# A change to a kernel

A Trainium2 kernel in Tile for eight cores. Each change is traced through the code before it is run; then its result is given, and at the end why.

## The reference

~~~python
import numpy as np
import jax
import jax.numpy as jnp
def _softmax(x, axis=-1):
    return jax.nn.softmax(x, axis=axis)
def _gelu(x):
    return jax.nn.gelu(x, approximate=True)
def _silu(x):
    return jax.nn.silu(x)
def _sigmoid(x):
    return jax.nn.sigmoid(x)
def _layernorm(x, axis=-1, eps=1e-05):
    m = jnp.mean(x, axis=axis, keepdims=True)
    v = jnp.var(x, axis=axis, keepdims=True)
    return (x - m) / jnp.sqrt(v + eps)
def _scatter_add(tgt, idx, src, axis=0):
    return tgt.at[idx].add(src)
def _segment_sum(src, seg, n):
    return jax.ops.segment_sum(src, seg, n)
kernel_name = 'mk_sandwich_d1_jaxref_r2_cc0a2e'
def setup_float32(seed: int=0):
    np.random.seed(seed)
    _w = jnp.asarray
    def _L0_attn_setup():
        import jax, jax.numpy as jnp
        import numpy as np
        B, S, D = (8, 1024, 512)
        key = jax.random.key(0)
        x = jax.random.normal(key, (B, S, D), dtype=jnp.float32)
        return {'x': x}
    _L0_attn_in = _L0_attn_setup()
    def _L0_ffn_setup():
        import jax, jax.numpy as jnp
        import numpy as np
        NUM_EXPERTS = 8
        TOP_K = 2
        D_MODEL = 512
        EXPERT_CAP = 256
        B, S = (4, 1024)
        key = jax.random.key(0)
        ks = jax.random.split(key, 4)
        scale = 1.0 / np.sqrt(D_MODEL)
        x = jax.random.normal(ks[0], (B, S, D_MODEL), dtype=jnp.float32)
        gate_w = jax.random.normal(ks[1], (D_MODEL, NUM_EXPERTS), dtype=jnp.float32) * scale
        w1 = jax.random.normal(ks[2], (NUM_EXPERTS, D_MODEL, EXPERT_CAP), dtype=jnp.float32) * scale
        b1 = jnp.zeros((NUM_EXPERTS, EXPERT_CAP), dtype=jnp.float32)
        w2 = jax.random.normal(ks[3], (NUM_EXPERTS, EXPERT_CAP, D_MODEL), dtype=jnp.float32) * (1.0 / np.sqrt(EXPERT_CAP))
        b2 = jnp.zeros((NUM_EXPERTS, D_MODEL), dtype=jnp.float32)
        return {'x': x, 'gate_w': gate_w, 'w1': w1, 'b1': b1, 'w2': w2, 'b2': b2}
    _L0_ffn_in = _L0_ffn_setup()
    _d = {'L0_attn_x': _L0_attn_in['x'], 'L0_ffn_gate_w': _L0_ffn_in['gate_w'], 'L0_ffn_w1': _L0_ffn_in['w1'], 'L0_ffn_b1': _L0_ffn_in['b1'], 'L0_ffn_w2': _L0_ffn_in['w2'], 'L0_ffn_b2': _L0_ffn_in['b2']}
    _x0 = _d['L0_attn_x']
    _d['L0_attn_x'] = jax.random.normal(jax.random.fold_in(jax.random.key(0), 1), (8, 1024, 512), dtype=_x0.dtype)
    del _x0
    return _d
def reference_float32(L0_attn_x, L0_ffn_gate_w, L0_ffn_w1, L0_ffn_b1, L0_ffn_w2, L0_ffn_b2):
    def _L0_attn_ref(x):
        import jax, jax.numpy as jnp
        import numpy as np
        B, S, D = (8, 1024, 512)
        scores = jnp.einsum('bid,bjd->bij', x, x)
        attn = jax.nn.softmax(scores, axis=1)
        context = jnp.einsum('bij,bjd->bid', attn, x)
        return context
    def _L0_ffn_ref(x, gate_w, w1, b1, w2, b2):
        import jax, jax.numpy as jnp
        import numpy as np
        NUM_EXPERTS = 8
        TOP_K = 2
        D_MODEL = 512
        EXPERT_CAP = 256
        B, S = (4, 1024)
        Bx, Sx, D = x.shape
        xt = x.reshape(-1, D)
        gates = jax.nn.softmax(xt @ gate_w, axis=-1)
        topk_g, topk_i = jax.lax.top_k(gates, TOP_K)
        tok_w = topk_g.sum(axis=-1)
        sel = (topk_i[:, :, None] == jnp.arange(NUM_EXPERTS)[None, None, :]).any(axis=1)
        h = jax.nn.gelu(jnp.einsum('nd,edh->enh', xt, w1) + b1[:, None, :], approximate=False)
        y = jnp.einsum('enh,ehd->end', h, w2) + b2[:, None, :]
        out = jnp.einsum('end,ne,n->nd', y, sel.astype(x.dtype), tok_w)
        return out.reshape(Bx, Sx, D)
    x = L0_attn_x
    x = x + _layernorm(_L0_attn_ref(_layernorm(x, axis=-1)), axis=-1)
    x = x + _layernorm(_L0_ffn_ref(_layernorm(x, axis=-1), L0_ffn_gate_w, L0_ffn_w1, L0_ffn_b1, L0_ffn_w2, L0_ffn_b2), axis=-1)
    return x
_drawn_inputs = setup_float32
def setup_float32(seed=0):
    import zlib
    import numpy as np
    out = dict(_drawn_inputs(seed))
    spreads = {'L0_ffn_b1': (0.0, 0.1), 'L0_ffn_b2': (0.0, 0.1)}
    factors = {}
    for name, (base, spread) in spreads.items():
        noise = np.random.default_rng([zlib.crc32(name.encode()), seed]).standard_normal(out[name].shape)
        drawn = base * np.exp(spread * noise) if base else spread * noise
        out[name] = jnp.asarray(drawn.astype(out[name].dtype))
    for name, factor in factors.items():
        out[name] = (out[name] * factor).astype(out[name].dtype)
    return out
def setup_inputs():
    return {k: jnp.asarray(v).astype(jnp.bfloat16) for k, v in setup_float32(0).items()}
def reference(**inputs):
    out = reference_float32(**{k: v.astype(jnp.float32) for k, v in inputs.items()})
    return jax.tree.map(lambda v: v.astype(jnp.bfloat16), out)
~~~

## The kernel

This version passes the check below.

~~~python
import contextlib
import concourse.bass as bass
from concourse import mybir
from concourse.libnrt import (
    PhysicalAddress,
    get_dma_mask_from_physical,
    logical_to_physical_core_id,
)
from concourse.masks import make_identity
ACT = mybir.ActivationFunctionType
ALU = mybir.AluOpType
AX = mybir.AxisListType
ET = mybir.EngineType
BF = mybir.dt.bfloat16
F32 = mybir.dt.float32
I32 = mybir.dt.int32
U32 = mybir.dt.uint32
EPS = 1e-5
NE = 8
D = 512
NT = 8
LIMIT = 128
def input_shard_spec():
    return {"L0_attn_x": (("core_a", "core_b", "hbm"), None, None)}
def kernel(tc, ins, outs):
    nc = tc.nc
    x, gw = ins["L0_attn_x"], ins["L0_ffn_gate_w"]
    w1, b1, w2, b2 = ins["L0_ffn_w1"], ins["L0_ffn_b1"], ins["L0_ffn_w2"], ins["L0_ffn_b2"]
    out = outs[0]
    V, A, G, T, S = nc.vector, nc.scalar, nc.gpsimd, nc.tensor, nc.sync
    groups = [[0, 1], [2, 3, 4], [5, 6, 7]]
    onchip = (0, 2)
    group_of = {i: n for n, g in enumerate(groups) for i in g}
    with (
        tc.tile_pool(name="const", bufs=1) as cp,
        tc.tile_pool(name="big", bufs=1) as bp,
        tc.tile_pool(name="work", bufs=3) as wp,
        tc.tile_pool(name="small", bufs=4) as sp,
        tc.tile_pool(name="dram", bufs=1, space=bass.MemoryType.DRAM) as dp,
        tc.psum_pool(name="ps1", bufs=1) as ps1,
        contextlib.ExitStack() as pools,
    ):
        recv = bp.tile([128, 7, NT, D], BF, name="recv")
        xs = bp.tile([128, NT, D], BF, name="xs")
        gws = cp.tile([128, 4, NE], BF, name="gws")
        b1s = cp.tile([128, NE, 2], BF, name="b1s")
        w1s = bp.tile([128, NE * 1024], BF, name="w1s")
        w2s = bp.tile([128, NE * 1024], BF, name="w2s")
        b2B = bp.tile([128, NE * D], BF, name="b2B")
        xg = [dp.tile([NE * 512, D], BF, name=f"xg{g}") for g in range(len(groups))]
        yg = [dp.tile([NE * 512, D], BF, name=f"yg{g}") for g in range(len(groups))]
        zt = cp.tile([128, D], BF, name="zt")
        G.memset(zt[:], 0.0)
        for t in range(NT):
            S.dma_start(out=xs[:, t, :], in_=x[0, t * 128:(t + 1) * 128, :])
        with nc.allow_non_contiguous_dma("small weights"):
            S.dma_start(out=gws[:], in_=gw.rearrange("(k p) e -> p k e", p=128))
            S.dma_start(out=b1s[:], in_=b1.rearrange("e (c p) -> p e c", p=128))
        x1 = bp.tile([128, NT, D], F32, name="x1")
        xT = x1[:, 0:4].rearrange("p a b -> p (a b)").bitcast(BF).rearrange("p (k t) -> p k t", k=4)
        for h in range(2):
            S.dma_start_transpose(out=xT[:, :, h * 512:(h + 1) * 512], in_=x[0, h * 512:(h + 1) * 512, :])
        def zero(g):
            S.dma_start(out=xg[g][0:1024, :].rearrange("(p r) d -> p r d", p=128),
                        in_=zt[:].unsqueeze(1).to_broadcast([128, 8, D]))
        for g in range(3):
            zero(g)
        for e in range(NE):
            S.dma_start(out=w1s[:, e * 1024:(e + 1) * 1024].rearrange("p (k h) -> p k h", k=4),
                        in_=w1[e].rearrange("(k p) h -> p k h", p=128))
        for e in range(NE):
            S.dma_start(out=w2s[:, e * 1024:(e + 1) * 1024].rearrange("p (c d) -> p c d", c=2),
                        in_=w2[e].rearrange("(c p) d -> p c d", p=128))
        S.dma_start(out=b2B[:], in_=b2[:, :].flatten().partition_broadcast(128))
        A.preload_act_table_set("natural_log_exp_and_others")
        eps = cp.tile([128, 1], F32, name="eps")
        G.memset(eps[:], EPS)
        ident = cp.tile([128, 128], BF, name="ident")
        make_identity(nc, ident[:])
        neg_half = cp.tile([128, 8], F32, name="neg_half")
        G.memset(neg_half[:], -0.5)
        ones_b = cp.tile([128, 128], BF, name="ones_b")
        G.memset(ones_b[:], 1.0)
        xnT = bp.tile([128, 4, 1024], BF, name="xnT")
        P = bp.tile([128, NT, 1024], BF, name="P")
        vhi = bp.tile([128, NT, D], BF, name="vhi")
        xth = xnT[:].rearrange("p k (a b) -> p (k a) b", a=2)
        ob = vhi
        mv0 = cp.tile([128, NT, 2], F32, name="mv0")
        r0 = cp.tile([128, NT], F32, name="r0")
        nb0 = cp.tile([128, NT], F32, name="nb0")
        xG = cp.tile([128, NT, NE], F32, name="xG")
        vG = cp.tile([128, NT, 2, NE], BF, name="vG")
        banks = [ps1.tile([128, 512], F32, name=f"bank{i}") for i in range(2)]
        turns = {"t": 0, "m": 0, "s": 0, "c": 0}
        def tp_turn(bank=None):
            turns["t"] += 1
            b = bank if bank is not None else turns["t"] % 2
            o = turns["t"] // 2 % 2 * 256 if bank is None else 0
            v = banks[b][:, o:o + 256]
            return v.bitcast(BF).rearrange("p (k c) -> p k c", k=4)
        def h_turn():
            turns["m"] += 1
            o = turns["m"] // 2 % 2 * 256
            return banks[turns["m"] % 2][:, o:o + 256].rearrange("p (a b) -> p a b", b=128)
        def m_turn(n, w, bank=None):
            if bank is not None:
                turns["c"] += 1
                o = 256 + turns["c"] % 8 * 32
                return banks[bank][:, o:o + n * w].rearrange("p (a b) -> p a b", b=w)
            turns["s"] += 1
            o = turns["s"] // 2 % 8 * 64
            return banks[turns["s"] % 2][:, o:o + n * w].rearrange("p (a b) -> p a b", b=w)
        upper = cp.tile([128, 128], BF, name="upper")
        G.affine_select(upper[:], ones_b[:], pattern=[[1, 128]], compare_op=ALU.is_gt, fill=0.0,
                        base=0, channel_multiplier=-1)
        iota8 = cp.tile([128, NE], F32, name="iota8")
        G.iota(iota8[:], pattern=[[1, NE]], base=0, channel_multiplier=0,
               allow_small_or_imprecise_dtypes=True)
        row = cp.tile([128, 1], F32, name="row")
        G.iota(row[:], pattern=[[1, 1]], base=-128, channel_multiplier=1, allow_small_or_imprecise_dtypes=True)
        b1f = cp.tile([128, NE * 2], F32, name="b1f")
        G.tensor_copy(b1f[:], b1s[:].rearrange("p e c -> p (e c)"))
        def stats(mv, src):
            st = sp.tile([128, 6], F32, name="st")
            V.bn_stats(st[:], src)
            V.bn_aggr(mv, st[:])
        def stats_pair(t0):
            p2 = slice(t0, t0 + 2)
            st = [sp.tile([128, 6], F32, name="st") for _ in range(2)]
            for q in range(2):
                V.bn_stats(st[q][:], xs[:, t0 + q, :])
            for q in range(2):
                V.bn_aggr(mv0[:, t0 + q, :], st[q][:])
            ve = sp.tile([128, 2], F32, name="ve")
            A.activation(ve[:], mv0[:, p2, 1], ACT.Ln, bias=eps[:])
            A.activation(r0[:, p2], ve[:], ACT.Exp, scale=-0.5)
        def norm_pair(t0):
            p2 = slice(t0, t0 + 2)
            V.scalar_tensor_tensor(nb0[:, p2], mv0[:, p2, 0], -1.0, r0[:, p2], ALU.mult, ALU.mult)
            xn = [wp.tile([128, D], BF, name="xn") for _ in range(2)]
            V.tensor_scalar(xn[0][:], xs[:, t0, :], mv0[:, t0, 0:1], r0[:, t0:t0 + 1], ALU.subtract, ALU.mult)
            A.activation(xn[1][:], xs[:, t0 + 1, :], ACT.Identity, bias=nb0[:, t0 + 1:t0 + 2],
                         scale=r0[:, t0 + 1:t0 + 2])
            for q in range(2):
                tp = tp_turn()
                for k in range(4):
                    T.transpose(tp[:, k, :], xn[q][:, k * 128:(k + 1) * 128], ident[:])
                A.copy(xnT[:, :, (t0 + q) * 128:(t0 + q + 1) * 128], tp)
        def spin(n):
            for _ in range(n):
                T.matmul(banks[1][:], lhsT=zt[:, 0:128], rhs=zt[:], start=True, stop=True)
        scores_pool = contextlib.ExitStack()
        ps2 = scores_pool.enter_context(tc.psum_pool(name="ps2", bufs=3))
        sc = {}
        def score(j, h):
            if h == 0:
                sc[j] = ps2.tile([128, 2, 512], F32, name="s"), sp.tile([128, 2], F32, name="mh")
            s = sc[j][0]
            for k in range(4):
                T.matmul(s[:, h, :], lhsT=xnT[:, k, j * 128:(j + 1) * 128],
                         rhs=xnT[:, k, h * 512:(h + 1) * 512], start=(k == 0), stop=(k == 3))
        def score_max(j, h):
            s, mh = sc[j][:2]
            V.reduce_max(mh[:, h:h + 1], s[:, h, :], axis=AX.X, negate=True)
        def gate_of_x(j):
            xgp = m_turn(2, NE)
            for k in range(4):
                T.matmul(xgp.rearrange("p a b -> p (a b)"), lhsT=xT[:, k, j * 128:(j + 1) * 128],
                         rhs=gcb[:, k].rearrange("p a b -> p (a b)"), start=(k == 0), stop=(k == 3))
            sc[j] += (xgp,)
        def prob(j):
            s, mh, xgp = sc[j]
            nm = sp.tile([128, 1], F32, name="nm")
            V.tensor_tensor(nm[:], mh[:, 0:1], mh[:, 1:2], ALU.min)
            sm = sp.tile([128, 1], F32, name="sm")
            A.activation(P[:, j, :], s[:].rearrange("p a b -> p (a b)"), ACT.Exp, bias=nm[:], accum_out=sm[:])
            V.tensor_copy(xG[:, j, :], xgp[:, 0])
            V.tensor_tensor(xG[:, j, :], xG[:, j, :], xgp[:, 1], ALU.add)
            sc[j] = sm
        def value(j):
            sm = sc[j]
            a = sp.tile([128, 1], F32, name="a")
            V.reciprocal(a[:], sm[:])
            V.tensor_mul(a[:], a[:], r0[:, j:j + 1])
            eng = G if j < 5 else V
            eng.tensor_scalar(vhi[:, j, :], xs[:, j, :], mv0[:, j, 0:1], a[:], ALU.subtract, ALU.mult)
            vg = sp.tile([128, NE], F32, name="vg")
            V.tensor_scalar(vg[:], xG[:, j, :], a[:], None, ALU.mult)
            V.tensor_copy(vG[:, j, 0, :], vg[:])
            V.tensor_tensor(vG[:, j, 1, :], vg[:], vG[:, j, 0, :], ALU.subtract)
        gm = cp.tile([128, NE], F32, name="gm")
        gc = cp.tile([128, 4, NE], F32, name="gc")
        gcb = cp.tile([128, 4, 2, NE], BF, name="gcb")
        def gate_weights():
            gmp = m_turn(1, NE)[:, 0]
            for k in range(4):
                T.matmul(gmp, lhsT=ones_b[:], rhs=gws[:, k, :], start=(k == 0), stop=(k == 3))
            V.tensor_scalar(gm[:], gmp, 1.0 / D, None, ALU.mult)
            V.tensor_tensor(gc[:], gws[:], gm[:].unsqueeze(1).to_broadcast([128, 4, NE]), ALU.subtract)
            V.tensor_copy(gcb[:, :, 0, :], gc[:])
            V.tensor_tensor(gcb[:, :, 1, :], gc[:], gcb[:, :, 0, :], ALU.subtract)
        with tc.manual_schedule(engines={ET.PE, ET.DVE, ET.Activation}):
            spin(10)
            stats_pair(0)
            stats_pair(2)
            norm_pair(0)
            stats_pair(4)
            norm_pair(2)
            spin(2)
            stats_pair(6)
            score(0, 0)
            norm_pair(4)
            score(1, 0)
            norm_pair(6)
            score(2, 0)
            gate_weights()
            score_max(0, 0)
            score_max(1, 0)
            for j in range(NT):
                if j > 2:
                    score(j, 0)
                score(j, 1)
                gate_of_x(j)
                if j > 1:
                    score_max(j, 0)
                score_max(j, 1)
                prob(j)
                if j:
                    value(j - 1)
            value(NT - 1)
        scores_pool.close()
        ps3 = pools.enter_context(tc.psum_pool(name="ps3", bufs=5))
        banks.append(pools.enter_context(tc.psum_pool(name="ps4", bufs=1)).tile([128, 512], F32, name="bank2"))
        nmx = cp.tile([128, NT], F32, name="nmx")
        V.tensor_scalar(nmx[:], mv0[:, :, 0], -1.0, None, ALU.mult)
        tws = cp.tile([128, NT], F32, name="tws")
        ew = cp.tile([128, NT], F32, name="ew")
        xslot = cp.tile([128, NT, 2], U32, name="xslot")
        pos = cp.tile([128, NT, 2], F32, name="pos")
        idf = cp.tile([128, NT, 2], F32, name="idf")
        past = cp.tile([128, NT, 2], F32, name="past")
        yslot = cp.tile([128, NT, 2], U32, name="yslot")
        selb = cp.tile([128, NT, NE], BF, name="selb")
        val = cp.tile([128, NT, NE], BF, name="val")
        oh = cp.tile([128, NT, 2, NE], BF, name="oh")
        mxs = cp.tile([128, NT, 8], F32, name="mxs")
        r2s = cp.tile([128, NT], F32, name="r2s")
        ctx = {}
        def context_mm(i0, j_outer=False, midway=None):
            c = [ps3.tile([128, D], F32, name="c") for _ in range(2)]
            m = m_turn(2, 2 * NE)
            def gate(q):
                sl = slice((i0 + q) * 128, (i0 + q + 1) * 128)
                for j in range(NT):
                    T.matmul(m[:, q, :], lhsT=P[:, j, sl], rhs=vG[:, j].rearrange("p a b -> p (a b)"),
                             start=(j == 0), stop=(j == NT - 1))
            def main(q, j):
                sl = slice((i0 + q) * 128, (i0 + q + 1) * 128)
                T.matmul(c[q][:], lhsT=P[:, j, sl], rhs=vhi[:, j, :], start=(j == 0), stop=(j == NT - 1))
            if j_outer:
                for j in range(NT):
                    main(0, j)
                    main(1, j)
                gate(0)
                gate(1)
            else:
                for q in range(2):
                    for j in range(NT):
                        main(q, j)
                    gate(q)
                    if q == 0 and midway:
                        midway()
            ctx[i0] = [c, m, sp.tile([128, 3], F32, name="vc")[:], sp.tile([128, 2], F32, name="rc"),
                       sp.tile([128, 2], F32, name="ss"), sp.tile([128, 2], F32, name="nbc")]
        def context_v(i0, q):
            c, m, vc, r, ss, nb = ctx[i0]
            if q == 0:
                sq = wp.tile([128, D], BF, name="sq", bufs=2)
                A.activation(sq[:], c[q][:], ACT.Square, scale=D ** -0.5, accum_out=vc[:, 0:1])
            else:
                stats(vc[:, 1:3], c[q][:])
        def rsqrt(out, v, scale, pool):
            if pool:
                G.tensor_scalar(v, v, scale, EPS, ALU.mult, ALU.add)
                G.tensor_tensor(out, v, neg_half[:, 0:2], ALU.pow)
            else:
                A.activation(v, v, ACT.Ln, bias=eps[:], scale=scale)
                A.activation(out, v, ACT.Exp, scale=-0.5)
        def warm():
            wt = sp.tile([128, 1], F32, name="wt", bufs=1)
            A.activation(wt[:], neg_half[:, 0:1], ACT.Gelu)
        def context_r(i0):
            c, m, vc, r, ss, nb = ctx[i0]
            rsqrt(r[:], vc[:, 0:3:2], 1.0, i0 == 6)
            if i0 == 6:
                mS = sp.tile([128, 2, 2 * NE], F32, name="mS", bufs=1)
                A.copy(mS[:], m)
                ctx[i0][1] = mS
        def context_x(i0):
            c, m, vc, r, ss, nb = ctx[i0]
            for q in range(2):
                i = i0 + q
                V.scalar_tensor_tensor(x1[:, i, :], c[q][:], r[:, q:q + 1], xs[:, i, :], ALU.mult, ALU.add)
                sq = wp.tile([128, D], BF, name="sq", bufs=2)
                A.activation(sq[:], x1[:, i, :], ACT.Square, bias=nmx[:, i:i + 1], accum_out=ss[:, q:q + 1])
        def context_r2(i0):
            c, m, vc, r, ss, nb = ctx[i0]
            p2 = slice(i0, i0 + 2)
            r2 = r2s[:, p2]
            rsqrt(r2, ss[:], 1.0 / D, i0 >= 4)
            eng = G if i0 >= 4 else V
            eng.tensor_tensor(nb[:], nmx[:, p2], r2, ALU.mult)
        def context_n(i0, qs=(0, 1)):
            nb = ctx[i0][5]
            for q in qs:
                A.activation(xth[:, i0 + q, :], x1[:, i0 + q, :], ACT.Identity, bias=nb[:, q:q + 1],
                             scale=r2s[:, i0 + q:i0 + q + 1])
        def context_g(i0):
            c, m, vc, r, ss, nb = ctx[i0]
            p2 = slice(i0, i0 + 2)
            lg = sp.tile([128, 2, NE], F32, name="lg")
            ix = sp.tile([128, 2, 8], U32, name="ix")
            for q in range(2):
                V.scalar_tensor_tensor(lg[:, q, :], m[:, q, 0:NE], r[:, q:q + 1], xG[:, i0 + q, :], ALU.mult, ALU.add)
            for q in range(2):
                V.scalar_tensor_tensor(lg[:, q, :], m[:, q, NE:], r[:, q:q + 1], lg[:, q, :], ALU.mult, ALU.add)
            for q in range(2):
                V.max(mxs[:, i0 + q, :], lg[:, q, :])
            for q in range(2):
                V.max_index(ix[:, q, :], mxs[:, i0 + q, :], lg[:, q, :])
            V.tensor_copy(idf[:, p2], ix[:, :, 0:2])
            G.tensor_scalar(past[:, p2], idf[:, p2], 256.0, 896.0 + 128 - LIMIT, ALU.mult, ALU.add)
            o = oh[:, p2]
            V.tensor_tensor(o.rearrange("p a b e -> p (a b) e"), iota8[:].unsqueeze(1).to_broadcast([128, 4, NE]),
                            idf[:, p2].rearrange("p a b -> p (a b)").unsqueeze(2).to_broadcast([128, 4, NE]),
                            ALU.is_equal)
            V.tensor_tensor(selb[:, p2, :], o[:, :, 0, :], o[:, :, 1, :], ALU.add)
        pres = {}
        def count_before(tiles):
            pre = m_turn(len(tiles), NE, 2)
            for q, i in enumerate(tiles):
                g = groups[group_of[i]]
                T.matmul(pre[:, q, :], lhsT=upper[:], rhs=selb[:, i, :], start=True, stop=(i == g[0]))
                for u in g[:g.index(i)]:
                    T.matmul(pre[:, q, :], lhsT=ones_b[:], rhs=selb[:, u, :], start=False, stop=(u == i - 1))
            pres[tiles[0]] = pre
        def slots(tiles):
            n, i0, pre = len(tiles), tiles[0], pres.pop(tiles[0])
            pt = slice(i0, i0 + n)
            V.scalar_tensor_tensor(val[:, pt], selb[:, pt], -128.0, pre, ALU.mult, ALU.add)
            pr = sp.tile([128, 2, 2, NE], F32, name="pr")
            for k in range(2):
                V.tensor_tensor(pr[:, 0:n, k, :], oh[:, pt, k, :], pre, ALU.mult)
            V.reduce_sum(pos[:, pt].rearrange("p a b -> p (a b)"),
                         pr[:, 0:n].rearrange("p a b e -> p (a b) e"), axis=AX.X)
            far = sp.tile([128, 2, 2], F32, name="far")
            V.scalar_tensor_tensor(far[:, 0:n], pos[:, pt], float(LIMIT), past[:, pt], ALU.is_ge, ALU.mult)
            near = sp.tile([128, 2, 2], F32, name="near")
            V.scalar_tensor_tensor(near[:, 0:n], idf[:, pt], 128.0, pos[:, pt], ALU.mult, ALU.add)
            V.tensor_add(xslot[:, pt], far[:, 0:n], near[:, 0:n])
            if any(group_of[i] not in onchip for i in tiles):
                G.tensor_scalar(yslot[:, pt], near[:, 0:n], 1023.0, None, ALU.min)
        scat = [[] for _ in groups]
        def scatter(i):
            gi = group_of[i]
            for k in range(2):
                ins_ = G.indirect_dma_start(
                    out=xg[gi][:, :], out_offset=bass.IndirectOffsetOnAxis(ap=xslot[:, i, k:k + 1], axis=0),
                    in_=xth[:, i, :], in_offset=None)
                for prev in scat[gi]:
                    tc.declare_no_dep(ins_.ins, prev.ins, reason="scatters write disjoint rows")
                scat[gi].append(ins_)
        dmx = cp.tile([128, NT, 8], F32, name="dmx")
        es = cp.tile([128, NT, 8], F32, name="es")
        def gate_probs(t0, t1):
            n = t1 - t0
            d = dmx[:, t0:t1]
            V.tensor_tensor(d, mxs[:, t0:t1], mxs[:, t0:t1, 0:1].to_broadcast([128, n, 8]), ALU.subtract)
            V.tensor_tensor(d, d, r2s[:, t0:t1].unsqueeze(2).to_broadcast([128, n, 8]), ALU.mult)
            A.activation(d, d, ACT.Tanh, scale=0.5)
            e = es[:, t0:t1]
            V.tensor_scalar(e, d, -1.0, 1.0, ALU.mult, ALU.add)
            V.reciprocal(e, e)
            V.scalar_tensor_tensor(e, d, 1.0, e, ALU.add, ALU.mult)
        def token_weights(t0, t1):
            se = sp.tile([128, NT], F32, name="se", bufs=1)
            V.reduce_sum(se[:, t0:t1], es[:, t0:t1], axis=AX.X)
            V.tensor_add(tws[:, t0:t1], es[:, t0:t1, 0], es[:, t0:t1, 1])
            V.reciprocal(tws[:, t0:t1], tws[:, t0:t1])
            V.tensor_mul(tws[:, t0:t1], tws[:, t0:t1], se[:, t0:t1])
            V.scalar_tensor_tensor(ew[:, t0:t1], tws[:, t0:t1], EPS, tws[:, t0:t1], ALU.mult, ALU.mult)
        state = {}
        xbs = {}
        yall = bp.tile([128, NE, D], BF, name="yall")
        ys = [yall, xs, yall]
        Pt = P[:].rearrange("p a b -> p (a b)")
        Q = 4
        xs0 = bp.tile([128, 2 * Q * D], BF, name="xs0")
        xst = [xs0[:], Pt[:, 0:2 * Q * D], Pt[:, 2 * Q * D:4 * Q * D]]
        def fetch(gi, h):
            xb = xst[gi][:, h * Q * D:(h + 1) * Q * D].rearrange("p (k t) -> p k t", k=4)
            S.dma_start_transpose(out=xb, in_=xg[gi][h * 512:(h + 1) * 512, :])
            for q in range(Q):
                xbs[gi, h * Q + q] = xb[:, :, q * 128:(q + 1) * 128]
        def stage_h(gi, b):
            xb = xbs.pop((gi, b))
            h = h_turn()
            for c2 in range(2):
                for k in range(4):
                    o = b * 1024 + k * 256 + c2 * 128
                    T.matmul(h[:, c2, :], lhsT=w1s[:, o:o + 128], rhs=xb[:, k, :], start=(k == 0), stop=(k == 3))
            hT = wp.tile([128, 2, 128], BF, name="hT", bufs=4)
            for c2 in range(2):
                A.activation(hT[:, c2, :], h[:, c2, :], ACT.Gelu, bias=b1f[:, b * 2 + c2:b * 2 + c2 + 1])
            state[gi, b] = hT
        def stage_y(gi, b):
            hT = state.pop((gi, b))
            y = ps3.tile([128, D], F32, name="c")
            ysb = ys[gi][:, b, :]
            for c2 in range(2):
                o = b * 1024 + c2 * 512
                T.matmul(y[:], lhsT=hT[:, c2, :], rhs=w2s[:, o:o + 512], start=(c2 == 0), stop=(c2 == 1))
            V.tensor_tensor(ysb, y[:], b2B[:, b * 512:(b + 1) * 512], ALU.add)
        def store(gi, h):
            S.dma_start(out=yg[gi][h * 512:(h + 1) * 512, :].rearrange("(q p) d -> p q d", p=128),
                        in_=ys[gi][:, h * 4:h * 4 + 4, :])
        selT = {}
        def select(i):
            bs = wp.tile([128, NE, 128], BF, name="bs", bufs=2)
            for h in range(2):
                bc = ps3.tile([128, 4, 128], F32, name="c")
                for e in range(4):
                    T.matmul(bc[:, e, :], lhsT=val[:, i, h * 4 + e:h * 4 + e + 1].to_broadcast([128, 128]),
                             rhs=ident[:], start=True, stop=True)
                A.copy(bs[:, h * 4:h * 4 + 4, :], bc[:])
            st = wp.tile([128, NE, 128], BF, name="selT")
            V.tensor_scalar(st[:], bs[:], row[:], None, ALU.is_equal)
            selT[i] = st
        def combine_pe(i, finish=True):
            st = selT.pop(i)
            f = ps3.tile([128, D], F32, name="c")
            for e in range(NE):
                T.matmul(f[:], lhsT=st[:, e, :], rhs=yall[:, e, :], start=(e == 0), stop=(e == NE - 1))
            if finish:
                finish_a(i, f[:])
            return f[:]
        over = []
        def count_all():
            cnt = m_turn(len(groups), NE, 2)
            for n, g in enumerate(groups):
                for u in g:
                    T.matmul(cnt[:, n, :], lhsT=ones_b[:], rhs=selb[:, u, :], start=(u == g[0]), stop=(u == g[-1]))
            over.append(cnt)
        def load_counts():
            cnt = over.pop()
            top = sp.tile([128, 1], F32, name="top", bufs=1)
            V.reduce_max(top[:], cnt, axis=AX.XY)
            ti = cp.tile([128, 1], I32, name="topi")
            V.tensor_copy(ti[:], top[:])
            over.append(ti)
        def load_all():
            _, vals = nc.values_load_multi_w_load_instructions(
                over[0][0:1, 0:1], engines=[ET.PE, ET.Activation, ET.DVE, ET.Pool, ET.SP], min_val=0, max_val=1024,
                skip_runtime_bounds_check_because="a count of at most 384")
            over.append(vals[0])
        def mend(*tiles):
            with tc.If(over[1] > LIMIT):
                for i in tiles:
                    dense_ffn(i)
        def dense_ffn(i):
            lo = banks[2][:, 0:256]
            hi = banks[2][:, 256:512]
            tp = lo.bitcast(BF).rearrange("p (k c) -> p k c", k=4)
            xd = xs0[:, 0:512].rearrange("p (k c) -> p k c", k=4)
            hd = xs0[:, 512:768].rearrange("p (k c) -> p k c", k=2)
            facc = xs0[:, 1024:2048].bitcast(F32)
            sf = sp.tile([128, NE], F32, name="sf", bufs=1)
            for k in range(4):
                T.transpose(tp[:, k, :], xth[:, i, k * 128:(k + 1) * 128], ident[:])
            V.tensor_copy(xd, tp)
            V.tensor_copy(sf[:], selb[:, i, :])
            V.memset(facc, 0.0)
            with tc.For_i(0, NE, 1) as e:
                h = lo.rearrange("p (a b) -> p a b", b=128)
                for c2 in range(2):
                    for k in range(4):
                        T.matmul(h[:, c2, :], lhsT=w1s[:, bass.ds(e * 1024 + (k * 256 + c2 * 128), 128)],
                                 rhs=xd[:, k, :], start=(k == 0), stop=(k == 3))
                for c2 in range(2):
                    A.activation(hd[:, c2, :], h[:, c2, :], ACT.Gelu, bias=b1f[:, bass.ds(e * 2 + c2, 1)])
                T.matmul(hi[:, 0:128], lhsT=selb[:, i, bass.ds(e, 1)].to_broadcast([128, 128]), rhs=ident[:],
                         start=True, stop=True)
                V.tensor_tensor(hd, hd, hi[:, 0:128].unsqueeze(1).to_broadcast([128, 2, 128]), ALU.mult)
                for q in range(2):
                    for c2 in range(2):
                        T.matmul(hi, lhsT=hd[:, c2, :], rhs=w2s[:, bass.ds(e * 1024 + (c2 * 512 + q * 256), 256)],
                                 start=(c2 == 0), stop=(c2 == 1))
                    V.tensor_tensor(facc[:, q * 256:(q + 1) * 256], facc[:, q * 256:(q + 1) * 256], hi, ALU.add)
                V.scalar_tensor_tensor(facc, b2B[:, bass.ds(e * D, D)], sf[:, bass.ds(e, 1)], facc, ALU.mult, ALU.add)
            finish_a(i, facc)
            finish_g(i, xs0[:, 2048:3072].bitcast(F32))
            finish_o(i)
        fin = {}
        def finish_a(i, f):
            mv = sp.tile([128, 2], F32, name="mvf")
            stats(mv[:], f)
            rr = sp.tile([128, 1], F32, name="rr")
            G.tensor_tensor(rr[:], mv[:, 1:2], ew[:, i:i + 1], ALU.add)
            G.tensor_tensor(rr[:], rr[:], neg_half[:, 0:1], ALU.pow)
            fin[i] = f, mv, rr
        def finish_g(i, g=None):
            f, mv, rr = fin[i]
            cc = sp.tile([128, 1], F32, name="cc")
            V.scalar_tensor_tensor(cc[:], mv[:, 0:1], -1.0, rr[:], ALU.mult, ALU.mult)
            if g is None:
                g = wp.tile([128, D], F32, name="g", bufs=2)[:]
            A.activation(g, f, ACT.Identity, bias=cc[:], scale=rr[:])
            fin[i] = g
        def finish_o(i):
            V.tensor_tensor(ob[:, i, :], fin.pop(i), x1[:, i, :], ALU.add)
        gathered = {}
        def gather(i):
            gi = group_of[i]
            ys = []
            for k in range(2):
                yk = wp.tile([128, D], BF, name=f"y{k}")
                G.indirect_dma_start(
                    out=yk[:], out_offset=None, in_=yg[gi][:, :],
                    in_offset=bass.IndirectOffsetOnAxis(ap=yslot[:, i, k:k + 1], axis=0))
                ys.append(yk)
            gathered[i] = ys
        def combine(i):
            ys = gathered.pop(i)
            f = wp.tile([128, D], BF, name="f", bufs=2)
            V.tensor_add(f[:], ys[0][:], ys[1][:])
            finish_a(i, f[:])
        started = []
        def root_of(arm):
            rank = arm.logical % 8
            return rank, logical_to_physical_core_id(arm.logical - rank, arm.node_id_4, trn_type="TRN2")
        def enter():
            cc = stack.enter_context(
                tc.collective(replica_groups=[list(range(8))], shared_outs=[recv[:]], sems=NT))
            started.append(cc)
        def send(tiles):
            cc = started[0]
            for arm in tc.SwitchCoreId([ET.Pool], n=128):
                rank, root = root_of(arm)
                if rank == 0 and len(started) == 1:
                    cc.wait_entry_barrier(synchronizes=[recv[:]])
                elif rank:
                    pa = PhysicalAddress.from_phys(root, node_id=arm.node_id_4)
                    for t in tiles:
                        cc.remote_dma(recv[:, rank - 1, t, :], ob[:, t, :], remote_sem=cc.sems[t],
                                      pid=pa.pnc, routing_id=pa.rid,
                                      dma_engine_mask=get_dma_mask_from_physical(arm.pa.phys, root))
            started.append(1)
        def collect(tiles):
            cc = started[0]
            for arm in tc.SwitchCoreId([ET.Pool, ET.SP], n=128):
                rank, root = root_of(arm)
                if rank == 0:
                    inc = 0
                    for r in range(1, 8):
                        ph = logical_to_physical_core_id(arm.logical + r, arm.node_id_4, trn_type="TRN2")
                        inc += bin(get_dma_mask_from_physical(ph, root)).count("1")
                    for t in tiles:
                        S.dma_start(out=out[0, t * 128:(t + 1) * 128, :], in_=ob[:, t, :])
                        cc.wait_inc(cc.sems[t], inc, acquire=[recv[:, :, t, :]])
                        S.dma_start(
                            out=out[1:8, t * 128:(t + 1) * 128, :].rearrange("r p d -> p r d"),
                            in_=recv[:, :, t, :])
        items = [(g, b) for g in range(len(groups)) for b in range(NE)]
        N = len(items)
        def do(*calls):
            return [(lambda f=f, a=a: f(*a)) for f, *a in calls]
        hooks = {0: do((context_n, 4, (1,)), (scatter, 4)),
                 1: do((context_x, 6), (context_r2, 6), (scatter, 5), (fetch, 1, 0), (fetch, 1, 1), (context_g, 6)),
                 2: do((context_n, 6, (0,))),
                 3: do((count_before, [6, 7]), (count_all,), (slots, [6, 7]), (load_counts,), (context_n, 6, (1,)),
                       (scatter, 6), (scatter, 7)),
                 4: do((select, 0)),
                 5: do((select, 1), (fetch, 2, 0), (fetch, 2, 1)),
                 7: do((gate_probs, 0, 8), (token_weights, 0, 8)),
                 10: do((load_all,),),
                 11: do((combine_pe, 0)),
                 12: do((finish_g, 0)),
                 13: do((store, 1, 0), (finish_o, 0), (mend, 0), (enter,), (send, [0])),
                 17: do((store, 1, 1), (combine_pe, 1), (collect, [0])),
                 18: do((finish_g, 1), (gather, 2), (gather, 3), (gather, 4)),
                 19: do((finish_o, 1), (mend, 1), (send, [1]), (collect, [1])),
                 20: do((select, 5)),
                 21: do((select, 6)),
                 22: do((combine, 2), (select, 7)),
                 23: do((finish_g, 2)),
                 N: do((finish_o, 2))}
        with contextlib.ExitStack() as stack:
            stack.enter_context(tc.manual_schedule(engines={ET.PE, ET.Pool, ET.SP, ET.DVE, ET.Activation}))
            context_mm(0, True)
            context_v(0, 0)
            context_v(0, 1)
            context_r(0)
            context_x(0)
            context_g(0)
            context_r2(0)
            context_mm(2)
            context_v(2, 0)
            context_n(0)
            context_v(2, 1)
            count_before([0, 1])
            slots([0, 1])
            scatter(0)
            scatter(1)
            fetch(0, 0)
            fetch(0, 1)
            context_r(2)
            context_x(2)
            context_g(2)
            context_r2(2)
            context_mm(4)
            context_v(4, 0)
            context_n(2)
            context_v(4, 1)
            count_before([2, 3])
            slots([2, 3])
            scatter(2)
            scatter(3)
            context_r(4)
            warm()
            context_x(4)
            context_g(4)
            context_mm(6)
            context_r2(4)
            context_v(6, 0)
            context_v(6, 1)
            context_r(6)
            context_n(4, (0,))
            count_before([4, 5])
            slots([4, 5])
            for n in range(N + 2):
                if n < N:
                    stage_h(*items[n])
                if n >= 2:
                    stage_y(*items[n - 2])
                for h in hooks.get(n, ()):
                    h()
            f5, f6, f7 = [combine_pe(i, False) for i in (5, 6, 7)]
            mend(2)
            send([2])
            collect([2])
            combine(3)
            finish_g(3)
            combine(4)
            finish_o(3)
            mend(3)
            send([3])
            collect([3])
            finish_g(4)
            finish_a(5, f5)
            finish_o(4)
            mend(4)
            send([4])
            collect([4])
            finish_g(5)
            finish_a(6, f6)
            finish_o(5)
            mend(5)
            send([5])
            collect([5])
            finish_g(6)
            finish_a(7, f7)
            finish_o(6)
            finish_g(7)
            finish_o(7)
            mend(6, 7)
            send([6])
            send([7])
            for i in (6, 7):
                collect([i])
~~~

## The check

Each version is built for the chip and then run in the instruction-level simulator with its race detector on. The run must end, and the outputs must be finite and agree with the reference within bounds. A version can fail by a data race, a semaphore race, a deadlock, NaN or inf, wrong values, a read of memory that it has not written, or a refusal by the build. The simulator fills memory that was never written with NaN and refuses most reads of bytes that still belong to an earlier tile. Tile gives a tile its slot at its first write; tiles of one tag take their slots in the order in which the code first writes them, while other ready work may be reordered; a deadlock over slots is found when the kernel is built.

## Change 1, to the kernel above

~~~diff
--- before.py
+++ after.py
@@ -137,11 +137,16 @@
             A.activation(r0[:, p2], ve[:], ACT.Exp, scale=-0.5)
         def norm_pair(t0):
             p2 = slice(t0, t0 + 2)
-            V.scalar_tensor_tensor(nb0[:, p2], mv0[:, p2, 0], -1.0, r0[:, p2], ALU.mult, ALU.mult)
+            if t0 < 4:
+                V.scalar_tensor_tensor(nb0[:, p2], mv0[:, p2, 0], -1.0, r0[:, p2], ALU.mult, ALU.mult)
             xn = [wp.tile([128, D], BF, name="xn") for _ in range(2)]
             V.tensor_scalar(xn[0][:], xs[:, t0, :], mv0[:, t0, 0:1], r0[:, t0:t0 + 1], ALU.subtract, ALU.mult)
-            A.activation(xn[1][:], xs[:, t0 + 1, :], ACT.Identity, bias=nb0[:, t0 + 1:t0 + 2],
-                         scale=r0[:, t0 + 1:t0 + 2])
+            if t0 < 4:
+                A.activation(xn[1][:], xs[:, t0 + 1, :], ACT.Identity, bias=nb0[:, t0 + 1:t0 + 2],
+                             scale=r0[:, t0 + 1:t0 + 2])
+            else:
+                V.tensor_scalar(xn[1][:], xs[:, t0 + 1, :], mv0[:, t0 + 1, 0:1], r0[:, t0 + 1:t0 + 2],
+                                ALU.subtract, ALU.mult)
             for q in range(2):
                 tp = tp_turn()
                 for k in range(4):
@@ -154,7 +159,7 @@
         ps2 = scores_pool.enter_context(tc.psum_pool(name="ps2", bufs=3))
         sc = {}
         def score(j, h):
-            if h == 0:
+            if j not in sc:
                 sc[j] = ps2.tile([128, 2, 512], F32, name="s"), sp.tile([128, 2], F32, name="mh")
             s = sc[j][0]
             for k in range(4):
@@ -164,71 +169,79 @@
             s, mh = sc[j][:2]
             V.reduce_max(mh[:, h:h + 1], s[:, h, :], axis=AX.X, negate=True)
         def gate_of_x(j):
-            xgp = m_turn(2, NE)
+            xgp = m_turn(1, NE)[:, 0]
             for k in range(4):
-                T.matmul(xgp.rearrange("p a b -> p (a b)"), lhsT=xT[:, k, j * 128:(j + 1) * 128],
-                         rhs=gcb[:, k].rearrange("p a b -> p (a b)"), start=(k == 0), stop=(k == 3))
+                for w in range(2):
+                    T.matmul(xgp, lhsT=xT[:, k, j * 128:(j + 1) * 128], rhs=gcb[:, k, w, :],
+                             start=(k == 0 and w == 0), stop=(k == 3 and w == 1))
             sc[j] += (xgp,)
-        def prob(j):
-            s, mh, xgp = sc[j]
-            nm = sp.tile([128, 1], F32, name="nm")
-            V.tensor_tensor(nm[:], mh[:, 0:1], mh[:, 1:2], ALU.min)
-            sm = sp.tile([128, 1], F32, name="sm")
-            A.activation(P[:, j, :], s[:].rearrange("p a b -> p (a b)"), ACT.Exp, bias=nm[:], accum_out=sm[:])
-            V.tensor_copy(xG[:, j, :], xgp[:, 0])
-            V.tensor_tensor(xG[:, j, :], xG[:, j, :], xgp[:, 1], ALU.add)
-            sc[j] = sm
-        def value(j):
-            sm = sc[j]
-            a = sp.tile([128, 1], F32, name="a")
-            V.reciprocal(a[:], sm[:])
-            V.tensor_mul(a[:], a[:], r0[:, j:j + 1])
-            eng = G if j < 5 else V
-            eng.tensor_scalar(vhi[:, j, :], xs[:, j, :], mv0[:, j, 0:1], a[:], ALU.subtract, ALU.mult)
-            vg = sp.tile([128, NE], F32, name="vg")
-            V.tensor_scalar(vg[:], xG[:, j, :], a[:], None, ALU.mult)
-            V.tensor_copy(vG[:, j, 0, :], vg[:])
-            V.tensor_tensor(vG[:, j, 1, :], vg[:], vG[:, j, 0, :], ALU.subtract)
+        def column(j):
+            u = j - 2
+            if u >= 0:
+                sm = sc[u]
+                a = sp.tile([128, 1], F32, name="a")
+                vg = sp.tile([128, NE], F32, name="vg")
+                V.reciprocal(a[:], sm[:])
+            if 1 < j < NT:
+                score_max(j, 0)
+            if u >= 0:
+                V.tensor_mul(a[:], a[:], r0[:, u:u + 1])
+            if j < NT:
+                score_max(j, 1)
+            if u >= 0:
+                V.tensor_scalar(vg[:], xG[:, u, :], a[:], None, ALU.mult)
+            if j < NT:
+                s, mh, xgp = sc[j]
+                nm = sp.tile([128, 1], F32, name="nm")
+                V.tensor_tensor(nm[:], mh[:, 0:1], mh[:, 1:2], ALU.min)
+                sm = sp.tile([128, 1], F32, name="sm")
+                A.activation(P[:, j, :], s[:].rearrange("p a b -> p (a b)"), ACT.Exp, bias=nm[:], accum_out=sm[:])
+                A.copy(xG[:, j, :], xgp)
+                sc[j] = sm
+            if u >= 0:
+                eng = G if u < 5 else V
+                eng.tensor_scalar(vhi[:, u, :], xs[:, u, :], mv0[:, u, 0:1], a[:], ALU.subtract, ALU.mult)
+                V.tensor_copy(vG[:, u, 0, :], vg[:])
+                V.tensor_tensor(vG[:, u, 1, :], vg[:], vG[:, u, 0, :], ALU.subtract)
         gm = cp.tile([128, NE], F32, name="gm")
         gc = cp.tile([128, 4, NE], F32, name="gc")
         gcb = cp.tile([128, 4, 2, NE], BF, name="gcb")
+        def gate_mean():
+            sc[2] = ps2.tile([128, 2, 512], F32, name="s"), sp.tile([128, 2], F32, name="mh")
+            for k in range(4):
+                T.matmul(sc[2][0][:, 1, 0:NE], lhsT=ones_b[:], rhs=gws[:, k, :], start=(k == 0), stop=(k == 3))
         def gate_weights():
-            gmp = m_turn(1, NE)[:, 0]
-            for k in range(4):
-                T.matmul(gmp, lhsT=ones_b[:], rhs=gws[:, k, :], start=(k == 0), stop=(k == 3))
-            V.tensor_scalar(gm[:], gmp, 1.0 / D, None, ALU.mult)
+            V.tensor_scalar(gm[:], sc[2][0][:, 1, 0:NE], 1.0 / D, None, ALU.mult)
             V.tensor_tensor(gc[:], gws[:], gm[:].unsqueeze(1).to_broadcast([128, 4, NE]), ALU.subtract)
             V.tensor_copy(gcb[:, :, 0, :], gc[:])
             V.tensor_tensor(gcb[:, :, 1, :], gc[:], gcb[:, :, 0, :], ALU.subtract)
         with tc.manual_schedule(engines={ET.PE, ET.DVE, ET.Activation}):
-            spin(10)
+            spin(9)
             stats_pair(0)
             stats_pair(2)
             norm_pair(0)
             stats_pair(4)
+            spin(2)
             norm_pair(2)
             spin(2)
             stats_pair(6)
+            gate_mean()
             score(0, 0)
             norm_pair(4)
             score(1, 0)
             norm_pair(6)
-            score(2, 0)
             gate_weights()
             score_max(0, 0)
+            score(2, 0)
             score_max(1, 0)
             for j in range(NT):
                 if j > 2:
                     score(j, 0)
                 score(j, 1)
                 gate_of_x(j)
-                if j > 1:
-                    score_max(j, 0)
-                score_max(j, 1)
-                prob(j)
-                if j:
-                    value(j - 1)
-            value(NT - 1)
+                column(j)
+            column(NT)
+            column(NT + 1)
         scores_pool.close()
         ps3 = pools.enter_context(tc.psum_pool(name="ps3", bufs=5))
         banks.append(pools.enter_context(tc.psum_pool(name="ps4", bufs=1)).tile([128, 512], F32, name="bank2"))
~~~

### Trace

1. The hunks, in order.
   - `norm_pair`: `nb0` and the ScalarE form remain only for `t0 < 4`. For t0 = 4 and 6 the second `xn` (tag `xn`, 3 slots) is written by `V.tensor_scalar`.
   - `score`: `sc[j]` is created by `if j not in sc`.
   - `gate_of_x`: eight matmuls into 8 columns of `banks`, where there were four into 16.
   - `prob` and `value` become `column(j)`, which finishes u = j - 2. `xG` is now written by `A.copy`.
   - `gate_mean` allocates `sc[2]` (tag `s`, 3 slots of 2 banks) early and writes 8 columns of its second bank. `gate_weights` reads them and takes no `m_turn`.
   - Driver: `spin(9)`, an added `spin(2)`, `score(2, 0)` after `gate_weights`, and two tail calls of `column`.

2. `nb0`: columns 4 to 7 are no longer written. Does anything still read them? Its only reader is `bias=nb0[:, t0 + 1:t0 + 2]`, now under `t0 < 4`, so columns 1 and 3 are read and 0 to 3 are written. The later biases in `context_x` and `context_n` come from `nmx`, made from `mv0`. The new `V.tensor_scalar` has one bf16 SBUF input and two fp32 `[128, 1]` scalars, legal because the Trainium skill on VectorE asks that two pointer scalars share a dtype. (x - m)·r equals the former r·x + nb. Closed.

3. Can the `xn` slots form a cycle now that VectorE writes both tiles? Number them 1 to 8. Tiles 5 and 6 need 2 and 3 freed, which are transposes of `norm_pair(0)` and `norm_pair(2)`. Tiles 7 and 8 need 4 and 5 freed, the last being the q = 0 transposes of `norm_pair(4)`. On PE those follow `gate_mean` and `score(0, 0)`. `gate_mean` needs `gws` (a DMA) and `ones_b` (a Pool memset); `score(0, 0)` needs `xnT` columns 0 to 511, copied by ScalarE for `norm_pair(0)` and `norm_pair(2)`. None needs VectorE work later than tile 5, so no cycle.

4. Added `spin(2)`: `T.matmul(banks[1][:], ...)` overwrites the whole of bank 1. Does it destroy a transpose still to be copied? In `norm_pair(0)` the turns are t = 1 (bank 1, offset 0) and t = 2 (bank 0, offset 0). The copy `A.copy(xnT[...], tp)` of t = 1 is earlier in the code, so the tile's write-after-read dependency holds the spin. ScalarE reaches that copy without anything later on PE. The next bank 1 transpose (t = 3) follows the spin on PE and writes its own columns.

5. Tag `s`. First writes go `sc[2]` (gate_mean), `sc[0]`, `sc[1]`: three slots, six banks, with two for `banks`, eight in all. `sc[3]` is first written by `score(3, 0)`, after `score(2, 1)` and `gate_of_x(2)` on PE. Even if it must take the slot of `sc[2]`, the release is the Exp of `column(2)`, whose inputs (`score(2, 1)`, both maxima) precede it. Later tiles repeat this. `mh` tiles are first written in the order 0, 1, 2, ... with four slots, each freed at its `nm`.

6. Does the early use of `sc[2]` leave wrong data? `gate_mean` closes its four-matmul group in `s[:, 1, 0:8]`. `score(2, 0)` writes `s[:, 0, :]`, another bank. `score(2, 1)` starts with `start=(k == 0)` over all 512 columns, and `V.tensor_scalar(gm[:], sc[2][0][:, 1, 0:NE], ...)` is earlier in the code, so the overwrite waits for that read. `score(2, *)` finds `2 in sc` and keeps the same tile; `gate_of_x(2)` then appends to the tuple. For j > 2 `sc[j]` is absent at `score(j, 0)` and created there.

7. `gate_of_x`: the start flag is set for k = 0, w = 0 only; the other seven accumulate. The PSUM page of the Trainium skill says a start clears written bits of its bank and a later matmul adds where its bit is set. PE issues the eight consecutively, so no other start falls between them. The result is hi + lo summed, as the removed copy-and-add gave. `m_turn(1, NE)[:, 0]` is `[128, 8]`, matching `gcb[:, k, w, :]`.

8. `column` by hand.
   - j = 0: u = -2, maximum of half 1, `nm`, Exp into `P[:, 0]`, copy of `xG[:, 0]`, `sc[0] = sm`. The half 0 maximum was taken by `score_max(0, 0)`.
   - j = 2: u = 0. `sm = sc[0]` feeds the reciprocal before the name is rebound; `xG[:, 0]` was written two columns earlier.
   - j = 7: u = 5, so VectorE writes `vhi[:, 5]`.
   - j = 8, 9: u = 6, 7, and each `j < NT` branch is skipped.

   All eight of `vhi` and `vG` are written, before `context_mm(0)` in the code. At most three `sm` tiles live in four slots. `a` is freed by Pool's `vhi` write for u < 5, which waits for nothing later on VectorE.

9. `A.copy(xG[:, j, :], xgp)` moves a PSUM read to ScalarE. Could PE write the bank at the same moment? `gate_of_x(j + 1)` uses the other bank; `gate_of_x(j + 2)` returns to it. Both accesses name the same `banks` tile, and Tile serializes a same-bank pair of engines within a tensor. The fp32 read is legal.

10. Dropping one `m_turn` shifts the later parity. The eight gates end at s = 8. `context_mm` then takes s = 9 (bank 1, column 256), 10 (bank 0, 320), 11 (bank 1, 320), 12 (bank 0, 384). Does `h_turn` overwrite a live one? `stage_h(0)` takes bank 1 columns 0 to 255, `stage_h(1)` bank 0 columns 256 to 511, `stage_h(2)` bank 1 columns 256 to 511. `context_g(0)`, `(2)` and `(4)` are all issued before the item loop, and for i0 = 6 `A.copy(mS[:], m)` precedes it with `context_g(6)` reading `mS`. Every reader precedes its overwriter in the code, so the tracked waits run forward.

11. Weighing: no fault was found. The riskiest new access is the gate mean held in the second bank of `sc[2]`; it closes because the `gm` line reads it before `score(2, 1)` restarts that bank on the same tile. Slot and bank waits all point backward in the code. The forecast is a pass.

Verdict before the run: it passes the check (chance of passing: 90 in 100).

### Result

The version passed the check.

## Why change 1 passed

A near version gave wrong values:

~~~text
AssertionError: relative error 1.181239e-01 > 2e-2
assert 0.11812392210282392 < 0.02
~~~

From that version to this one (the hunks that bear on the fault; one other is left out):

~~~diff
--- before.py
+++ after.py
@@ -160,5 +160,5 @@
         sc = {}
         def score(j, h):
-            if h == 0:
+            if j not in sc:
                 sc[j] = ps2.tile([128, 2, 512], F32, name="s"), sp.tile([128, 2], F32, name="mh")
             s = sc[j][0]
@@ -170,38 +170,47 @@
             V.reduce_max(mh[:, h:h + 1], s[:, h, :], axis=AX.X, negate=True)
         def gate_of_x(j):
-            xgp = m_turn(2, NE)
+            xgp = m_turn(1, NE)[:, 0]
             for k in range(4):
-                T.matmul(xgp.rearrange("p a b -> p (a b)"), lhsT=xT[:, k, j * 128:(j + 1) * 128],
-                         rhs=gcb[:, k].rearrange("p a b -> p (a b)"), start=(k == 0), stop=(k == 3))
+                for w in range(2):
+                    T.matmul(xgp, lhsT=xT[:, k, j * 128:(j + 1) * 128], rhs=gcb[:, k, w, :],
+                             start=(k == 0 and w == 0), stop=(k == 3 and w == 1))
             sc[j] += (xgp,)
-        def prob(j):
-            s, mh, xgp = sc[j]
-            nm = sp.tile([128, 1], F32, name="nm")
-            V.tensor_tensor(nm[:], mh[:, 0:1], mh[:, 1:2], ALU.min)
-            sm = sp.tile([128, 1], F32, name="sm")
-            A.activation(P[:, j, :], s[:].rearrange("p a b -> p (a b)"), ACT.Exp, bias=nm[:], accum_out=sm[:])
-            V.tensor_copy(xG[:, j, :], xgp[:, 0])
-            V.tensor_tensor(xG[:, j, :], xG[:, j, :], xgp[:, 1], ALU.add)
-            sc[j] = sm
-        def value(j):
-            sm = sc[j]
-            a = sp.tile([128, 1], F32, name="a")
-            V.reciprocal(a[:], sm[:])
-            V.tensor_mul(a[:], a[:], r0[:, j:j + 1])
-            eng = G if j < 5 else V
-            eng.tensor_scalar(vhi[:, j, :], xs[:, j, :], mv0[:, j, 0:1], a[:], ALU.subtract, ALU.mult)
-            vg = sp.tile([128, NE], F32, name="vg")
-            V.tensor_scalar(vg[:], xG[:, j, :], a[:], None, ALU.mult)
-            V.tensor_copy(vG[:, j, 0, :], vg[:])
-            V.tensor_tensor(vG[:, j, 1, :], vg[:], vG[:, j, 0, :], ALU.subtract)
+        def column(j):
+            u = j - 2
+            if u >= 0:
+                sm = sc[u]
+                a = sp.tile([128, 1], F32, name="a")
+                vg = sp.tile([128, NE], F32, name="vg")
+                V.reciprocal(a[:], sm[:])
+            if 1 < j < NT:
+                score_max(j, 0)
+            if u >= 0:
+                V.tensor_mul(a[:], a[:], r0[:, u:u + 1])
+            if j < NT:
+                score_max(j, 1)
+            if u >= 0:
+                V.tensor_scalar(vg[:], xG[:, u, :], a[:], None, ALU.mult)
+            if j < NT:
+                s, mh, xgp = sc[j]
+                nm = sp.tile([128, 1], F32, name="nm")
+                V.tensor_tensor(nm[:], mh[:, 0:1], mh[:, 1:2], ALU.min)
+                sm = sp.tile([128, 1], F32, name="sm")
+                A.activation(P[:, j, :], s[:].rearrange("p a b -> p (a b)"), ACT.Exp, bias=nm[:], accum_out=sm[:])
+                A.copy(xG[:, j, :], xgp)
+                sc[j] = sm
+            if u >= 0:
+                eng = G if u < 5 else V
+                eng.tensor_scalar(vhi[:, u, :], xs[:, u, :], mv0[:, u, 0:1], a[:], ALU.subtract, ALU.mult)
+                V.tensor_copy(vG[:, u, 0, :], vg[:])
+                V.tensor_tensor(vG[:, u, 1, :], vg[:], vG[:, u, 0, :], ALU.subtract)
         gm = cp.tile([128, NE], F32, name="gm")
         gc = cp.tile([128, 4, NE], F32, name="gc")
         gcb = cp.tile([128, 4, 2, NE], BF, name="gcb")
-        gmp = m_turn(1, NE)[:, 0]
         def gate_mean():
+            sc[2] = ps2.tile([128, 2, 512], F32, name="s"), sp.tile([128, 2], F32, name="mh")
             for k in range(4):
-                T.matmul(gmp, lhsT=ones_b[:], rhs=gws[:, k, :], start=(k == 0), stop=(k == 3))
+                T.matmul(sc[2][0][:, 1, 0:NE], lhsT=ones_b[:], rhs=gws[:, k, :], start=(k == 0), stop=(k == 3))
         def gate_weights():
-            V.tensor_scalar(gm[:], gmp, 1.0 / D, None, ALU.mult)
+            V.tensor_scalar(gm[:], sc[2][0][:, 1, 0:NE], 1.0 / D, None, ALU.mult)
             V.tensor_tensor(gc[:], gws[:], gm[:].unsqueeze(1).to_broadcast([128, 4, NE]), ALU.subtract)
             V.tensor_copy(gcb[:, :, 0, :], gc[:])
~~~

The gate mean could have broken most easily: change 1 computes it in `gate_mean()`, before `norm_pair(4)`, and reads it in `gate_weights()`, after `norm_pair(6)`. In this version it lies in `sc[2][0][:, 1, 0:NE]`. Nothing writes there until `score(2, 1)`, which the code places after the `V.tensor_scalar(gm[:], ...)` that reads it; `if j not in sc` keeps `score(2, 0)` on that same tile.

The near version held it in `gmp = m_turn(1, NE)[:, 0]`, taken once. With `turns["s"]` at 1 that is `banks[1]`, columns 0 to 7. `tp_turn` counts separately, so the q = 0 transposes of `norm_pair(4)`, turn 5, take `banks[1]`, columns 0 to 255. They overwrite the mean before `gm` reads it.

Tile orders overlapping accesses as the code writes them, so it serializes the overwrite rather than reporting it. `gm` is then taken from transposed `xn` data; `gc` and `gcb` are wrong, and with them the gate logits. The values stay finite, which fits relative error 1.181239e-01 against 2e-2. The message names no buffer, so this site comes from the code. In the kernel before the change, `gate_weights` issued the matmuls and read `gmp` at once, with no transpose between. The rule is from the code: two turn counters share two banks.

On a chip. No chip run of this version is shown, and a pass in the simulator leaves that open.

The trace in hindsight. Step 6 decided it: the mean's bank is not rewritten until `score(2, 1)`, after `gm` has read it, and step 11 names that as the riskiest access. Step 4 has one false number: "t = 2 (bank 0, offset 0)". The code gives `turns["t"] // 2 % 2 * 256`, which is 256 for t = 2; the step's conclusion concerns bank 1 and t = 1, so it stands. The turns in step 10 recount correctly: s = 9 to 12 give columns 256, 320, 320 and 384. The pass settles the slot questions of steps 3 and 5. No step rested on a left-out line.

To carry over. When a PSUM result's matmuls are moved earlier than its reader, list every rotating allocator that shares its bank and compute their columns for the turns issued in between; ordering by Tile does not preserve the value.
